# A change to a kernel

A Trainium2 kernel in raw Bass. Each change is traced through the code before it is run; then its result is given, and at the end why.

## The inputs

The reference program's inputs, by name, type and shape:

~~~text
x: float32 [4, 512, 128]
ctx_768: float32 [4, 154, 96]
mask_BxS_bf1: bool [4, 512]
mask_BxS2_bf1: bool [4, 154]
mask_BxS2_bk0: bool [4, 154]
g_xattn: float32 [4]
g_ffn: float32 [4]
L0_xattn_Wq: float32 [128, 128]
L0_xattn_Wk: float32 [96, 128]
L0_xattn_Wv: float32 [96, 128]
L0_xattn_W_film_in: float32 [128, 256]
L0_xattn_b_film_in: float32 [256]
L0_xattn_W_film_out: float32 [128, 256]
L0_xattn_b_film_out: float32 [256]
L0_xattn_g_norm_in: float32 [128]
L0_xattn_b_norm_in: float32 [128]
L0_xattn_g_norm_out: float32 [128]
L0_xattn_b_norm_out: float32 [128]
L0_xattn_g_ffn: float32 [128]
L0_xattn_b_ffn: float32 [128]
L0_xattn_W1: float32 [128, 512]
L0_xattn_b1: float32 [512]
L0_xattn_W2: float32 [512, 128]
L0_xattn_b2: float32 [128]
L0_xattn_log_dt: float32 [128]
L0_xattn_A_re: float32 [128, 64]
L0_xattn_A_im: float32 [128, 64]
L0_xattn_C_re: float32 [128, 64]
L0_xattn_C_im: float32 [128, 64]
L0_xattn_D_skip: float32 [128]
L0_xattn_mod_gate: float32 []
L0_ffn_weight: float32 [128, 128]
L0_ffn_ln_gamma: float32 [128]
L0_ffn_ln_beta: float32 [128]
L1_xattn_ln_x_g: float32 [96]
L1_xattn_ln_x_b: float32 [96]
L1_xattn_ln_l_g: float32 [128]
L1_xattn_ln_l_b: float32 [128]
L1_xattn_qn_g: float32 [64]
L1_xattn_kn_g: float32 [64]
L1_xattn_Wq: float32 [128, 128]
L1_xattn_Wkv: float32 [256, 96]
L1_xattn_Wlkv: float32 [256, 128]
L1_xattn_Wo: float32 [128, 128]
L1_xattn_bo: float32 [128]
L1_ffn_router_w: float32 [64, 128]
L1_ffn_correction_bias: float32 [64]
L1_ffn_up_w: float32 [64, 128, 64]
L1_ffn_down_w: float32 [64, 64, 128]
L1_ffn_shared_up_w: float32 [128, 256]
L1_ffn_shared_down_w: float32 [256, 128]
L2_xattn_Wq: float32 [128, 1024]
L2_xattn_Wk: float32 [96, 1024]
L2_xattn_Wv: float32 [96, 1024]
L2_xattn_Wo: float32 [1024, 128]
L2_xattn_bo: float32 [128]
L2_ffn_router_w: float32 [128, 64]
L2_ffn_shared_gate_w: float32 [128, 64]
L2_ffn_shared_up_w: float32 [128, 64]
L2_ffn_shared_down_w: float32 [64, 128]
L2_ffn_expert_gate_k: float32 [64, 128, 64]
L2_ffn_expert_up_k: float32 [64, 128, 64]
L2_ffn_expert_down_k: float32 [64, 64, 128]
L3_xattn_Wq: float32 [128, 1024]
L3_xattn_Wk: float32 [96, 1024]
L3_xattn_Wv: float32 [96, 1024]
L3_xattn_Wout: float32 [1024, 128]
L3_xattn_bout: float32 [128]
L3_ffn_Wg: float32 [128, 8]
L3_ffn_bg: float32 [8]
L3_ffn_W1: float32 [8, 128, 512]
L3_ffn_b1: float32 [8, 512]
L3_ffn_W2: float32 [8, 512, 128]
L3_ffn_b2: float32 [8, 128]
~~~

## The kernel

This version passes the check below. Parts that the changes do not touch are left out, as marked.

~~~python
import concourse.bass as bass
from concourse import mybir
from contextlib import ExitStack
FP32 = mybir.dt.float32
BF16 = mybir.dt.bfloat16
U8 = mybir.dt.uint8
ALU = mybir.AluOpType
ACT = mybir.ActivationFunctionType
AX = mybir.AxisListType
BATCH, SEQ, DIM = 4, 512, 128
KEYS, CDIM = 154, 96
PART = 128
TOKENS = BATCH * SEQ
TILES = TOKENS // PART
BLOCKS = TOKENS // 512
# ... lines 16 to 25 left out
class Chain:
    def __init__(self, eng, sem):
        self.eng, self.sem, self.n = eng, sem, 0
# ... lines 29 to 31 left out
    def wait(self):
        if self.n:
            self.eng.wait_ge(self.sem, self.n)
    def clear(self):
# ... lines 36 to 41 stand in the diff
            return ctx.enter_context(nc.sbuf_tensor(name, shape, dt))
        self.x = sb("x_tokens", [PART, TILES, DIM])
        self.xn = sb("x_norm", [PART, TILES, DIM])
# ... lines 45 to 50 left out
        self.semaphores = []
    def semaphore(self, nc, name):
        self.semaphores.append(nc.alloc_semaphore(name=name))
        return self.semaphores[-1]
    def clear_semaphores(self, nc):
        share = lambda n: self.semaphores[n::4]
# ... lines 57 to 73 left out
        for s in self.semaphores:
            nc.release_semaphore(s)
        self.semaphores = []
# ... lines 77 to 88 left out
def setup(nc, m, a):
    with ExitStack() as ctx:
        sem = lambda n: m.semaphore(nc, n)
# ... lines 92 to 136 left out
def norm(nc, m, name, src, eps, dst, turned_to=None, T_scale=None, T_bias=None):
    with ExitStack() as ctx:
        sb = lambda n, s: ctx.enter_context(nc.sbuf_tensor(f"{name}_{n}", s, FP32))
        sem = lambda n: m.semaphore(nc, f"{name}_{n}")
# ... lines 141 to 180 left out
    half = rest["half"]
# ... lines 182 to 193 left out
    def __init__(self, kind, layer, prefix, experts, norm_eps=1e-5):
        self.kind, self.layer, self.prefix, self.experts = kind, layer, prefix, experts
        self.hidden = 4096 // experts
        self.rows = PART
def moe(nc, m, a, mix):
    E, kind, p = mix.experts, mix.kind, mix.prefix
    CHUNKS, SLOTS = 32, 4
    TURNS = CHUNKS // SLOTS
    with ExitStack() as ctx:
        sb = lambda n, s, dt=FP32: ctx.enter_context(nc.sbuf_tensor(f"{p}_{n}", s, dt))
        sem = lambda n: m.semaphore(nc, f"{p}_{n}")
# ... lines 205 to 209 left out
        up = sb("up", [DIM, SLOTS, PART])
        up2 = sb("up2", [DIM, SLOTS, PART]) if kind == "swiglu" else None
        down = sb("down", [PART, SLOTS, DIM])
        bias = sb("hidden_bias", [PART, CHUNKS + SLOTS]) if kind == "gelu" else None
        bias_now = sb("hidden_bias_now", [PART, SLOTS]) if kind == "gelu" else None
# ... lines 215 to 221 left out
        w_in, w_used = [sem(f"w_in{j}") for j in range(SLOTS)], sem("w_used")
        h_ready, share_ready = sem("h_ready"), sem("share_ready")
        act_ready, act2_ready, hid_ready, hid_used = sem("act_ready"), sem("act2_ready"), sem("hid_ready"), sem("hid_used")
        first_h, first_act, first_used = sem("first_h"), sem("first_act"), sem("first_used")
        acc_kept, y_turned, x_added = sem("acc_kept"), sem("y_turned"), sem("x_added")
        first_in = sem("first_in")
        bias_set = sem("bias_set")
        LOADS = 3 if kind == "swiglu" else 2
        FIRST_LOADS = {"relu2": 2, "swiglu": 3, "gelu": 2}[kind]
        first_relu = sem("first_relu")
        def up_rows(c, turn, j):
            if kind == "relu2":
                return [a[p + "_up_w"][bass.ds(c * 2, 2)].rearrange("e h i -> h e i")]
            if kind == "swiglu":
# ... lines 236 to 238 left out
        if kind == "relu2":
            down_all = a[p + "_down_w"].rearrange("e i h -> (e i) h")
        elif kind == "swiglu":
# ... lines 242 to 244 left out
        SHARED = {"relu2": [PART, PART], "swiglu": [64], "gelu": []}[kind]
        if SHARED:
            s_up = sb("shared_up", [DIM, len(SHARED), SHARED[0]])
            s_up2 = sb("shared_up2", [DIM, 1, 64]) if kind == "swiglu" else None
            s_down = sb("shared_down", [SHARED[0], len(SHARED), DIM])
        else:
            s_down = sb("bias_down", [8, DIM])
        with nc.Block() as block:
            @block.sync
            def _(sp):
                if kind == "relu2":
                    sp.dma_start(s_up[:], a[p + "_shared_up_w"].rearrange("h (c i) -> h c i", i=PART)).then_inc(first_in, 16)
                    sp.dma_start(s_down[:], a[p + "_shared_down_w"].rearrange("(c i) h -> i c h", i=PART)).then_inc(first_in, 16)
                elif kind == "swiglu":
                    sp.dma_start(s_up[:, 0, :], a[p + "_shared_gate_w"]).then_inc(first_in, 16)
                    sp.dma_start(s_up2[:, 0, :], a[p + "_shared_up_w"]).then_inc(first_in, 16)
                    sp.dma_start(s_down[:, 0, :], a[p + "_shared_down_w"]).then_inc(first_in, 16)
                else:
                    sp.dma_start(s_down[:], a[p + "_b2"]).then_inc(first_in, 16)
                    sp.dma_start(bias[:, 0:CHUNKS], a[p + "_b1"]).then_inc(first_in, 16)
                def load(j, turn):
                    c = turn * SLOTS + j
                    for w, rows in zip((up, up2), up_rows(c, turn, j)):
                        sp.dma_start(w[:, j, :].rearrange("p (e i) -> p e i", e=rows.shape[1]), rows).then_inc(w_in[j], 16)
                    sp.dma_start(down[:, j, :], down_all[bass.ds(c * PART, PART), :]).then_inc(w_in[j], 16)
                for j in range(SLOTS):
# ... lines 271 to 284 stand in the diff
                        pe.matmul(ps_acc[:, t, :], s_down[:], share32[0:8, t * BLOCK:(t + 1) * BLOCK], start=True, stop=False,
                                  skip_group_check=True)
                else:
                    n = 0
                    for s, width in enumerate(SHARED):
                        for t in range(BLOCKS):
                            if n >= 2 or (kind == "swiglu" and n):
                                pe.wait_ge(first_act, n - 1 if kind == "relu2" else n)
                            rhs = m.xt[:, t * BLOCK:(t + 1) * BLOCK]
                            if kind == "relu2":
# ... lines 295 to 302 left out
                def products(it, k, ahead):
                    j, t = divmod(k, BLOCKS)
                    n = it * UNITS + k
                    rhs = m.xt[:, t * BLOCK:(t + 1) * BLOCK]
                    if t == 0:
# ... lines 308 to 324 stand in the diff
                                   start=True, stop=only)
                    if not only:
                        mm = pe.matmul(ps_m[:, k % 2, :], spread[0:64, at], share_low[:, t * BLOCK:(t + 1) * BLOCK],
                                       start=False, stop=True)
                    mm.then_inc(share_ready, 1)
                products(0, 0, 0)
                with pe.Fori(0, TURNS) as it:
                    for k in range(UNITS):
                        j, t = divmod(k, BLOCKS)
                        if k + 1 < UNITS:
# ... lines 335 to 341 stand in the diff
                for t in range(BLOCKS):
                    pe.wait_ge(acc_kept, t + 1)
                    if t >= 2:
                        pe.wait_ge(x_added, t - 1)
                    for at in range(PER_BLOCK):
                        i = t * PER_BLOCK + at
                        mm = pe.transpose(ps_h[:, t % 2, at * PART:(at + 1) * PART], y[:, i * PART:(i + 1) * PART], m.ident[:])
# ... lines 349 to 354 stand in the diff
                        act.wait_ge(first_h, n + 1)
                        if kind == "relu2":
                            nc.scalar.activation(act_a[:, n % 2, :], ps_h[:, n % 2, :], ACT.Relu).then_inc(first_relu, 1)
# ... lines 358 to 366 left out
                if kind == "relu2":
                    act.wait_ge(first_act, n)
                with act.Fori(0, TURNS) as it:
                    for k in range(UNITS):
# ... lines 371 to 387 stand in the diff
                                act.wait_ge(bias_set, it * SLOTS + j + 2)
# ... lines 389 to 398 stand in the diff
                        if n >= 2:
                            dve.wait_ge(first_used, n - 1)
# ... lines 401 to 403 left out
                elif kind == "relu2":
                    dve.wait_ge(first_used, 2 * BLOCKS)
                if kind == "gelu":
                    dve.memset(bias[:, CHUNKS:], 0.0).then_inc(bias_set, 1)
                    dve.wait_ge(first_in, 16 * FIRST_LOADS)
                    dve.wait_ge(bias_set, 1)
                    for j in range(SLOTS - 1):
                        dve.tensor_copy(bias_now[:, j:j + 1], bias[:, j:j + 1]).then_inc(bias_set, 1)
                    dve.tensor_copy(bias_now[:, SLOTS - 1:], bias[:, SLOTS - 1:SLOTS]).then_inc(bias_set, 1)
                with dve.Fori(0, TURNS) as it:
# ... lines 414 to 441 stand in the diff
                            j = k // BLOCKS
                            dve.tensor_scalar(bias_now[:, j:j + 1], bias[:, bass.ds(it * SLOTS + (SLOTS + j), 1)], 1.0, None,
                                              ALU.mult).then_inc(bias_set, 1)
                for t in range(BLOCKS):
                    dve.wait_ge(y_turned, t + 1)
                    rows = m.x[:, t * PER_BLOCK:(t + 1) * PER_BLOCK, :].rearrange("p t d -> p (t d)")
                    dve.scalar_tensor_tensor(rows, ps_h[:, t % 2, :], m.gate[:, LAYERS + mix.layer:LAYERS + mix.layer + 1],
                                             rows, ALU.mult, ALU.add).then_inc(x_added, 1)
def route(nc, m, a, mix, share, share_low, share32, spread):
    E, kind, p = mix.experts, mix.kind, mix.prefix
    ROWS = mix.rows
    with ExitStack() as ctx:
        sb = lambda n, s, dt=FP32: ctx.enter_context(nc.sbuf_tensor(f"{p}_r_{n}", s, dt))
        sem = lambda n: m.semaphore(nc, f"{p}_r_{n}")
# ... lines 456 to 464 left out
        half = sb("half", [PART, TILES, E], BF16)
# ... lines 466 to 472 left out
        rowsT = sb("router_rows", [64, DIM]) if kind == "relu2" else None
        with nc.Block() as block:
            @block.sync
            def _(sp):
                if kind == "relu2":
                    sp.dma_start(rowsT[:], a[p + "_router_w"]).then_inc(router_in, 16)
                    sp.dma_start(offset[:], a[p + "_correction_bias"].rearrange("(o e) -> o e", o=1).to_broadcast([PART, E])).then_inc(offset_in, 16)
                elif kind == "swiglu":
# ... lines 481 to 512 left out
            def _(pe):
                pe.wait_ge(router_in, 16)
                if kind == "relu2":
# ... lines 516 to 543 left out
            def _(dve):
# ... lines 545 to 566 left out
                if kind == "relu2":
# ... lines 568 to 593 left out
                elif kind == "swiglu":
# ... lines 595 to 643 left out
def attention_tables(nc, m, a, at, keysT, values):
    p, H, DH, G = at.prefix, at.heads, at.head_dim, at.G
    GROUPS = H // 4
    with ExitStack() as ctx:
        sb = lambda n, s: ctx.enter_context(nc.sbuf_tensor(f"{p}_pre_{n}", s, FP32))
        sem = lambda n: m.semaphore(nc, f"{p}_pre_{n}")
# ... lines 650 to 761 left out
def attention_tokens(nc, m, at, keysT, values):
    p, G, U = at.prefix, at.G, at.units
    TURNS, UNITS = TILES // 2, 2 * U
    WIDTH = UNIT // G
    with ExitStack() as ctx:
        sb = lambda n, s: ctx.enter_context(nc.sbuf_tensor(f"{p}_{n}", s, FP32))
        sem = lambda n: m.semaphore(nc, f"{p}_{n}")
# ... lines 769 to 779 left out
        tile_ready, s_ready, less_ready, prob_ready = sem("tile_ready"), sem("s_ready"), sem("less_ready"), sem("prob_ready")
        share_ready, scaled_ready, t_ready, t_kept = sem("share_ready"), sem("scaled_ready"), sem("t_ready"), sem("t_kept")
        pv_done, x_added = sem("pv_done"), sem("x_added")
        grouped = lambda v: v.rearrange("p (g k) -> p g k", g=G)
# ... lines 784 to 789 stand in the diff
                    half, u = divmod(k, U)
                    base = u * UNIT if G == 1 else (u * BATCH + turn // 2) * UNIT
                    if u == 0:
# ... lines 793 to 796 left out
                scores(0, 0)
                scores(0, 1)
                with pe.Fori(0, TURNS) as it:
# ... lines 800 to 806 stand in the diff
                            rows = PART if c < 4 else ULAST
                            out = ps_a[:, k % 2, c * PART:(c + 1) * PART] if c < 4 else ps_b[0:ULAST, 0:PART]
                            if G == 1:
# ... lines 810 to 812 left out
                        mm.then_inc(t_ready, 1)
                        pe.wait_ge(prob_ready, n + 1)
# ... lines 815 to 821 stand in the diff
                            v = values[0:rows, bass.ds(base + c, 1), :].rearrange("k o d -> k (o d)")
                            mm = pe.matmul(ps_o[:, 0:DIM], probT[0:rows, k % 2, c, :], v,
# ... lines 824 to 826 left out
            def _(act):
                with act.Fori(0, TURNS) as it:
                    for k in range(UNITS):
# ... lines 830 to 837 stand in the diff
                                                       bias=less[:, k % 2, g:g + 1], accum_out=total[:, k % 2, g:g + 1])
# ... lines 839 to 844 stand in the diff
                def maxima(n, k):
                    dve.wait_ge(s_ready, n + 1)
# ... lines 847 to 851 left out
                with dve.Fori(0, TURNS) as it:
                    for k in range(UNITS):
# ... lines 854 to 865 stand in the diff
                        if u == U - 1:
                            dve.wait_ge(pv_done, n + 1)
                            rows = m.x[:, bass.ds(it * 2 + half, 1), :].rearrange("p o d -> p (o d)")
                            dve.scalar_tensor_tensor(rows, ps_o[:, 0:DIM], m.gate[:, at.layer:at.layer + 1], rows,
# ... lines 870 to 879 stand in the diff
                                               ALU.mult).then_inc(scaled_ready, 1)
                        else:
                            pool.tensor_tensor(grouped(scaled[:, k % 2, :]), grouped(prob[:, k % 2, :]),
                                               share[:, k % 2, :].unsqueeze(2).to_broadcast([PART, G, WIDTH]),
                                               ALU.mult).then_inc(scaled_ready, 1)
# ... lines 885 to 901 left out
def latent_context(nc, m, a, kT, v, masked):
    R, N = CTX_CHUNK, 2 * BATCH
    with ExitStack() as ctx:
        sb = lambda n, s, dt=FP32: ctx.enter_context(nc.sbuf_tensor(f"latc_{n}", s, dt))
        sem = lambda n: m.semaphore(nc, f"latc_{n}")
# ... lines 907 to 993 left out
def latent_projections(nc, m, a, kT, v, qT, masked):
    with ExitStack() as ctx:
        sb = lambda n, s, dt=FP32: ctx.enter_context(nc.sbuf_tensor(f"latq_{n}", s, dt))
        sem = lambda n: m.semaphore(nc, f"latq_{n}")
# ... lines 998 to 1076 left out
def latent_tokens(nc, m, kT, v, qT, masked):
    U, TURNS, UNITS = 2, TILES // 2, 4
    keys = kT[:].rearrange("p b k -> p (b k)")
    with ExitStack() as ctx:
        sb = lambda n, s: ctx.enter_context(nc.sbuf_tensor(f"lata_{n}", s, FP32))
        sem = lambda n: m.semaphore(nc, f"lata_{n}")
# ... lines 1083 to 1090 left out
        names = ("tile_ready", "s_ready", "mask_added", "less_ready", "prob_ready", "share_ready", "t_ready", "t_kept", "pv_done", "o_kept")
        tile_ready, s_ready, mask_added, less_ready, prob_ready, share_ready, t_ready, t_kept, pv_done, o_kept = (sem(n) for n in names)
        CUT = [(c * PART, PART) for c in range(LAT_CHUNKS)] + [(SEQ, CTX_CHUNK), (SEQ + CTX_CHUNK, CTX_CHUNK)]
# ... lines 1094 to 1099 stand in the diff
                    half, u = divmod(k, U)
                    if u == 0:
                        pe.wait_ge(tile_ready, turn * 2 + half + 1)
# ... lines 1103 to 1108 left out
                with pe.Fori(0, TURNS) as it:
                    for k in range(UNITS):
                        n = it * UNITS + k
                        half, u = divmod(k, U)
                        pe.wait_ge(prob_ready, n + 1)
                        for c, (at, rows) in enumerate(CUT):
                            out = ps_a[:, k % 2, c * PART:(c + 1) * PART] if c < 4 else ps_b[0:rows, (c - 4) * PART:(c - 3) * PART]
                            mm = pe.transpose(out, prob[:, k % 2, at:at + rows], m.ident[:])
                        mm.then_inc(t_ready, 1)
# ... lines 1118 to 1124 stand in the diff
                        mm.then_inc(pv_done, 1)
            @block.scalar
            def _(act):
                with act.Fori(0, TURNS) as it:
# ... lines 1129 to 1140 stand in the diff
                def maxima(n, k, turn):
                    dve.wait_ge(s_ready, n + 1)
                    part = ps_s[:, k % 2, SEQ:L1_KEYS]
# ... lines 1144 to 1150 left out
                with dve.Fori(0, TURNS) as it:
                    for k in range(UNITS):
                        n = it * UNITS + k
# ... lines 1154 to 1171 stand in the diff
def latent_output(nc, m, a):
    with ExitStack() as ctx:
        sb = lambda n, s: ctx.enter_context(nc.sbuf_tensor(f"lato_{n}", s, FP32))
        sem = lambda n: m.semaphore(nc, f"lato_{n}")
        w, bias = sb("w", [DIM, DIM]), sb("bias", [PART, DIM])
        w_in, steps, turned, kept, y_ready, x_added = (sem(n) for n in ("w_in", "steps", "turned", "kept", "y_ready", "x_added"))
# ... lines 1178 to 1180 left out
        with nc.Block() as block:
# ... lines 1182 to 1204 left out
            def _(dve):
# ... lines 1206 to 1212 left out
                for t in range(BLOCKS):
                    rows = m.x[:, 4 * t:4 * t + 4, :].rearrange("p t d -> p (t d)")
                    dve.wait_ge(y_ready, t + 1)
                    dve.scalar_tensor_tensor(rows, ps_y[:, t, :], gate, rows, ALU.mult, ALU.add).then_inc(x_added, 1)
def ternary(nc, m, a):
    QB, EPS, ROUND = 128.0, 1e-5, 1.5 * 2.0 ** 23
    with ExitStack() as ctx:
        sb = lambda n, s: ctx.enter_context(nc.sbuf_tensor(f"tern_{n}", s, FP32))
        sem = lambda n: m.semaphore(nc, f"tern_{n}")
# ... lines 1222 to 1224 left out
        w_in, steps, rows_done, all_done, w_ready, x_ready, y_ready, x_added = (sem(n) for n in ("w_in", "steps", "rows_done", "all_done", "w_ready", "x_ready", "y_ready", "x_added"))
        ps_y = ctx.enter_context(nc.psum_tensor("tern_ps_y", [PART, 4, BLOCK], FP32))
        with nc.Block() as block:
# ... lines 1228 to 1238 left out
            def _(dve):
# ... lines 1240 to 1259 left out
                for t in range(BLOCKS):
                    rows = m.x[:, 4 * t:4 * t + 4, :].rearrange("p t d -> p (t d)")
                    dve.wait_ge(y_ready, t + 1)
                    dve.scalar_tensor_tensor(rows, ps_y[:, t, :], factor[:], rows, ALU.mult, ALU.add).then_inc(x_added, 1)
# ... lines 1264 to 1292 left out
def film_tables(nc, m, a, keysT, values, masked, weight):
    H = L0_HEADS
    with ExitStack() as ctx:
        sb = lambda n, s, dt=FP32: ctx.enter_context(nc.sbuf_tensor(f"filmt_{n}", s, dt))
        sem = lambda n: m.semaphore(nc, f"filmt_{n}")
# ... lines 1298 to 1374 left out
def film_tokens(nc, m, keysT, values, masked, weight, mod):
    H, W = L0_HEADS, L0_HEADS * KEYS
    keys = keysT[:].rearrange("p b k -> p (b k)")
    with ExitStack() as ctx:
        sb = lambda n, s: ctx.enter_context(nc.sbuf_tensor(f"filma_{n}", s, FP32))
        sem = lambda n: m.semaphore(nc, f"filma_{n}")
# ... lines 1381 to 1389 left out
        ps_f = ctx.enter_context(nc.psum_tensor("filma_ps_f", [PART, BLOCK], FP32))
        names = ("tile_ready", "s_ready", "s_kept", "steps", "top_ready", "e_ready", "share_ready", "left_ready", "prob_ready", "t_ready", "t_kept", "f_ready", "f_kept", "zeroed")
        tile_ready, s_ready, s_kept, steps, top_ready, e_ready, share_ready, left_ready, prob_ready, t_ready, t_kept, f_ready, f_kept, zeroed = (sem(n) for n in names)
# ... lines 1393 to 1398 stand in the diff
                    n = turn * 2 + h
                    pe.wait_ge(tile_ready, n + 1)
                    base = (turn // 2) * W
                    pe.matmul(ps_s[:, h, 0:BLOCK], tile_x[:, h, :], keys[:, bass.ds(base, BLOCK)], start=True, stop=True)
                    pe.matmul(ps_s[:, h, BLOCK:W], tile_x[:, h, :], keys[:, bass.ds(base + BLOCK, W - BLOCK)], start=True, stop=True).then_inc(s_ready, 1)
                scores(0, 0)
# ... lines 1405 to 1422 stand in the diff
                            mm = pe.matmul(ps_f[:], probT[0:rows, c, :], v[0:rows], start=(c == 0), stop=(c == 1))
# ... lines 1424 to 1438 stand in the diff
                            nc.scalar.activation(e_all[:, h, cols], score[:, h, cols], ACT.Exp, scale=L0_SCALE, bias=bias)
                            nc.scalar.activation(e_rest[:, h, cols], rest[:, h, cols], ACT.Exp, scale=L0_SCALE, bias=bias)
# ... lines 1441 to 1476 stand in the diff
                dve.memset(ps_f[:], 0.0).then_inc(zeroed, 1)
                dve.wait_ge(zeroed, 2)
                c = Chain(dve, steps)
                fetch(0, 0)
                fetch(1, 1)
                with dve.Fori(0, TILES // 2) as it:
# ... lines 1483 to 1493 stand in the diff
                                cols = slice(g * KEYS, (g + 1) * KEYS)
                                src = (score if r == 0 else rest)[:, h, cols]
                                c.did(dve.max(top[:, h, g, 8 * r:8 * r + 8], src))
# ... lines 1497 to 1509 left out
def state_kernel(nc, m, a, kernel_dram):
    S = STATES
    with ExitStack() as ctx:
        sb = lambda n, s, dt=FP32: ctx.enter_context(nc.sbuf_tensor(f"ssmk_{n}", s, dt))
        sem = lambda n: m.semaphore(nc, f"ssmk_{n}")
# ... lines 1515 to 1520 left out
        cosy, siny, half, th = sb("cosy", [PART, DIM]), sb("siny", [PART, DIM]), sb("half", [PART, DIM]), sb("th", [PART, DIM])
# ... lines 1522 to 1534 left out
        with nc.Block() as block:
# ... lines 1536 to 1570 left out
            def _(dve):
                c = Chain(dve, steps)
                step = lambda ins: (c.did(ins), c.wait())
                tt = lambda out, a0, a1, op: step(dve.tensor_tensor(out, a0, a1, op))
# ... lines 1575 to 1589 left out
                tt(dt_row[:], dt_row[:], two_n[:].bitcast(FP32), ALU.mult)
                dve.wait_ge(params_in, 32)
                step(dve.tensor_scalar(turns[:], ai, 1.0 / (2 * 3.141592653589793), None, ALU.mult))
                tt(turns[:], turns[:], dt_row[:], ALU.mult)
# ... lines 1594 to 1597 left out
                tt(cang[:], across(turns[:], COARSE), along(coarse_l, COARSE), ALU.mult)
                step(reduced(csin[:], coarse[:], cang[:], 0.0))
                reduced(ccos[:], coarse[:], cang[:], 0.25).then_inc(dve_ready, 1)
                tt(angle[:], across(turns[:], FINE), along(fine_l, FINE), ALU.mult)
# ... lines 1602 to 1606 left out
                tt(th[:], th[:], tmp[:], ALU.mult)
                step(dve.tensor_scalar(th[:], th[:], 2.0, None, ALU.mult))
                tt(wr[:], th[:], cosy[:], ALU.mult)
                tt(half[:], half[:], half[:], ALU.mult)
                step(dve.scalar_tensor_tensor(wr[:], half[:], -2.0, wr[:], ALU.mult, ALU.add))
                step(dve.scalar_tensor_tensor(wi[:], th[:], 1.0, siny[:], ALU.add, ALU.mult))
                tt(den[:], ar, ar, ALU.mult)
                tt(tmp[:], ai, ai, ALU.mult)
                tt(den[:], den[:], tmp[:], ALU.add)
                step(dve.reciprocal(den[:], den[:]))
                tt(qr[:], wr[:], ar, ALU.mult)
                tt(tmp[:], wi[:], ai, ALU.mult)
                tt(qr[:], qr[:], tmp[:], ALU.add)
                tt(qr[:], qr[:], den[:], ALU.mult)
                tt(qi[:], wi[:], ar, ALU.mult)
                tt(tmp[:], wr[:], ai, ALU.mult)
                tt(qi[:], qi[:], tmp[:], ALU.subtract)
                tt(qi[:], qi[:], den[:], ALU.mult)
                tt(wr[:], cr, qr[:], ALU.mult)
                tt(tmp[:], ci, qi[:], ALU.mult)
                tt(wr[:], wr[:], tmp[:], ALU.subtract)
                tt(wi[:], cr, qi[:], ALU.mult)
                tt(tmp[:], ci, qr[:], ALU.mult)
                tt(wi[:], wi[:], tmp[:], ALU.add)
# ... lines 1631 to 1636 left out
                tt(ccos[:], ccos[:], across(c1[:], COARSE), ALU.mult)
                tt(csin[:], csin[:], across(c2[:], COARSE), ALU.mult)
                tt(ccos[:], ccos[:], csin[:], ALU.add)
                tt(coarse[:], ccos[:], cmag[:], ALU.mult)
# ... lines 1641 to 1650 left out
def state_space(nc, m, a, kernel_dram, u, mod, z):
    with ExitStack() as ctx:
        sb = lambda n, s, dt=FP32: ctx.enter_context(nc.sbuf_tensor(f"conv_{n}", s, dt))
        sem = lambda n: m.semaphore(nc, f"conv_{n}")
# ... lines 1655 to 1766 left out
def feed_forward(nc, m, a, z):
    CH = 4
    with ExitStack() as ctx:
        sb = lambda n, s, dt=FP32: ctx.enter_context(nc.sbuf_tensor(f"ff_{n}", s, dt))
        sem = lambda n: m.semaphore(nc, f"ff_{n}")
# ... lines 1772 to 1777 left out
        UNITS = BLOCKS * CH
# ... lines 1779 to 1827 left out
def add_out(nc, m, z):
    with ExitStack() as ctx:
        steps = m.semaphore(nc, "addout_steps")
# ... lines 1831 to 1867 left out
L1_FFN = Mixture("relu2", 1, "L1_ffn", 64)
L2_FFN = Mixture("swiglu", 2, "L2_ffn", 64)
# ... lines 1870 to 1935 left out
    half = np.arange(SEQ) + 0.5
# ... lines 1937 to 1952 left out
~~~

## The check

Each version is built for the chip and then run in the instruction-level simulator with its race detector on. The run must end, and the outputs must be finite and agree with the reference within bounds. A version can fail by a data race, a semaphore race, a deadlock, NaN or inf, wrong values, a read of memory that it has not written, or a refusal by the build. The simulator fills memory that was never written with NaN and refuses most reads of bytes that still belong to an earlier tile.

## Change 1, to the kernel above

~~~diff
--- before.py
+++ after.py
@@ -36,6 +36,10 @@
         self.wait()
         self.eng.sem_clear(self.sem)
         self.n = 0
+START = 1
+def start(eng, *semaphores):
+    for s in semaphores:
+        eng.sem_inc(s, START)
 class Memory:
     def __init__(self, nc, ctx):
         def sb(name, shape, dt=FP32):
@@ -271,14 +275,15 @@
                     load(j, 0)
                 with sp.Fori(0, TURNS - 1) as it:
                     for j in range(SLOTS):
-                        sp.wait_ge(w_used, it * SLOTS + j + 1)
+                        sp.wait_ge(w_used, it * SLOTS + j + 1 + START)
                         load(j, it + 1)
-                sp.wait_ge(w_used, (TURNS - 1) * SLOTS + 1)
+                sp.wait_ge(w_used, (TURNS - 1) * SLOTS + 1 + START)
                 load(0, 0)
                 sp.wait_ge(w_in[0], 16 * LOADS * (TURNS + 1))
             UNITS = SLOTS * BLOCKS
             @block.tensor
             def _(pe):
+                start(pe, hid_used, w_used)
                 pe.wait_ge(first_in, 16 * FIRST_LOADS)
                 if kind == "gelu":
                     for t in range(BLOCKS):
@@ -308,17 +313,17 @@
                         pe.wait_ge(w_in[j], (it + 1) * (16 * LOADS))
                     if kind == "swiglu":
                         if ahead != 0:
-                            pe.wait_ge(act_ready, n)
+                            pe.wait_ge(act_ready, n + START)
                         pe.matmul(ps_h[:, 0, :], up[:, j, :], rhs, start=True, stop=True).then_inc(h_ready, 1)
                         if ahead != 0:
-                            pe.wait_ge(act2_ready, n)
+                            pe.wait_ge(act2_ready, n + START)
                         pe.matmul(ps_h[:, 1, :], up2[:, j, :], rhs, start=True, stop=True).then_inc(h_ready, 1)
                     else:
                         if ahead != 0:
-                            pe.wait_ge(act_ready, n - 1)
+                            pe.wait_ge(act_ready, n - 1 + START)
                         pe.matmul(ps_h[:, k % 2, :], up[:, j, :], rhs, start=True, stop=True).then_inc(h_ready, 1)
                     if ahead != 0:
-                        pe.wait_ge(hid_ready, n - 1)
+                        pe.wait_ge(hid_ready, n - 1 + START)
                     at = bass.ds((it * SLOTS + j) * PART, PART)
                     only = E != 64
                     mm = pe.matmul(ps_m[:, k % 2, :], spread[:, at], share[:, t * BLOCK:(t + 1) * BLOCK],
@@ -335,7 +340,7 @@
                             products(it, k + 1, 1)
                         else:
                             products(it + 1, 0, 1)
-                        pe.wait_ge(hid_ready, it * UNITS + k + 1)
+                        pe.wait_ge(hid_ready, it * UNITS + k + 1 + START)
                         mm = pe.matmul(ps_acc[:, t, :], down[:, j, :], hidden[:, k % 2, :], start=False, stop=False,
                                        skip_group_check=True)
                         mm.then_inc(w_used if t == BLOCKS - 1 else hid_used, 1)
@@ -349,6 +354,7 @@
                     mm.then_inc(y_turned, 1)
             @block.scalar
             def _(act):
+                start(act, act_ready, *([act2_ready] if kind == "relu2" else []))
                 n = 0
                 for s, width in enumerate(SHARED):
                     for t in range(BLOCKS):
@@ -371,17 +377,17 @@
                         n = it * UNITS + k
                         if kind == "swiglu":
                             act.wait_ge(h_ready, it * (2 * UNITS) + 2 * k + 1)
-                            act.wait_ge(act2_ready, it * UNITS + max(k - 1, 0))
+                            act.wait_ge(act2_ready, it * UNITS + max(k - 1, 0) + START)
                             nc.scalar.activation(act_a[:, k % 2, :], ps_h[:, 0, :], ACT.Silu).then_inc(act_ready, 1)
                         elif kind == "relu2":
-                            act.wait_ge(act2_ready, it * UNITS + max(k - 1, 0))
+                            act.wait_ge(act2_ready, it * UNITS + max(k - 1, 0) + START)
                             act.wait_ge(h_ready, n + 1)
                             nc.scalar.activation(act_a[:, k % 2, :], ps_h[:, k % 2, :], ACT.Relu).then_inc(act_ready, 1)
-                            act.wait_ge(act_ready, n + 1)
-                            act.wait_ge(hid_ready, it * UNITS + max(k - 1, 0))
+                            act.wait_ge(act_ready, n + 1 + START)
+                            act.wait_ge(hid_ready, it * UNITS + max(k - 1, 0) + START)
                             nc.scalar.activation(act_b[:, k % 2, :], act_a[:, k % 2, :], ACT.Square).then_inc(act2_ready, 1)
                         else:
-                            act.wait_ge(hid_ready, it * UNITS + max(k - 1, 0))
+                            act.wait_ge(hid_ready, it * UNITS + max(k - 1, 0) + START)
                             act.wait_ge(h_ready, n + 1)
                             j = k // BLOCKS
                             if k % BLOCKS == 0:
@@ -389,10 +395,11 @@
                             nc.scalar.activation(act_b[:, k % 2, :], ps_h[:, k % 2, :], ACT.Gelu,
                                                  bias=bias_now[:, j:j + 1]).then_inc(act_ready, 1)
                 for t in range(BLOCKS):
-                    act.wait_ge(w_used, CHUNKS)
+                    act.wait_ge(w_used, CHUNKS + START)
                     nc.scalar.activation(y[:, t * BLOCK:(t + 1) * BLOCK], ps_acc[:, t, :], ACT.Copy).then_inc(acc_kept, 1)
             @block.vector
             def _(dve):
+                start(dve, hid_ready, *([act2_ready] if kind == "swiglu" else []))
                 if kind == "swiglu":
                     for n in range(BLOCKS):
                         dve.wait_ge(first_relu, n + 1)
@@ -414,28 +421,28 @@
                     for k in range(UNITS):
                         n = it * UNITS + k
                         if kind == "swiglu":
-                            dve.wait_ge(act_ready, n + 1)
+                            dve.wait_ge(act_ready, n + 1 + START)
                             dve.wait_ge(h_ready, it * (2 * UNITS) + 2 * k + 2)
-                            dve.wait_ge(hid_ready, it * UNITS + max(k - 1, 0))
+                            dve.wait_ge(hid_ready, it * UNITS + max(k - 1, 0) + START)
                             dve.tensor_tensor(act_b[:, k % 2, :], act_a[:, k % 2, :], ps_h[:, 1, :],
                                               ALU.mult).then_inc(act2_ready, 1)
-                            dve.wait_ge(act2_ready, n + 1)
+                            dve.wait_ge(act2_ready, n + 1 + START)
                         elif kind == "relu2":
-                            dve.wait_ge(act2_ready, n + 1)
+                            dve.wait_ge(act2_ready, n + 1 + START)
                         else:
-                            dve.wait_ge(act_ready, n + 1)
+                            dve.wait_ge(act_ready, n + 1 + START)
                         dve.wait_ge(share_ready, n + 1)
                         before = k - 2
                         if before >= 0:
                             tj, tt = divmod(before, BLOCKS)
                             if tt == BLOCKS - 1:
-                                dve.wait_ge(w_used, it * SLOTS + tj + 1)
+                                dve.wait_ge(w_used, it * SLOTS + tj + 1 + START)
                             else:
-                                dve.wait_ge(hid_used, it * (UNITS - SLOTS) + tj * (BLOCKS - 1) + tt + 1)
+                                dve.wait_ge(hid_used, it * (UNITS - SLOTS) + tj * (BLOCKS - 1) + tt + 1 + START)
                         elif k == 0:
-                            dve.wait_ge(hid_used, it * (UNITS - SLOTS))
+                            dve.wait_ge(hid_used, it * (UNITS - SLOTS) + START)
                         else:
-                            dve.wait_ge(w_used, it * SLOTS)
+                            dve.wait_ge(w_used, it * SLOTS + START)
                         dve.tensor_tensor(hidden[:, k % 2, :], act_b[:, k % 2, :], ps_m[:, k % 2, :],
                                           ALU.mult).then_inc(hid_ready, 1)
                         if kind == "gelu" and k % BLOCKS == BLOCKS - 1:
@@ -784,6 +791,7 @@
         with nc.Block() as block:
             @block.tensor
             def _(pe):
+                start(pe, t_ready)
                 def scores(turn, k):
                     if k >= UNITS:
                         turn, k = turn + 1, k - UNITS
@@ -800,7 +808,7 @@
                     for k in range(UNITS):
                         n = it * UNITS + k
                         half, u = divmod(k, U)
-                        pe.wait_ge(scaled_ready, n + 1)
+                        pe.wait_ge(scaled_ready, n + 1 + START)
                         if G == 1:
                             pe.wait_ge(prob_ready, n + 1)
                         for c in range(UCHUNKS):
@@ -815,7 +823,7 @@
                         scores(it, k + 2)
                         pe.wait_ge(t_kept, it * (2 * UNITS) + (2 * k + 2))
                         if u == 0:
-                            pe.wait_ge(x_added, it * 2 + half)
+                            pe.wait_ge(x_added, it * 2 + half + START)
                         base = u * UCHUNKS if G == 1 else (u * BATCH + it // 2) * UCHUNKS
                         for c in range(UCHUNKS):
                             rows = PART if c < 4 else ULAST
@@ -830,8 +838,8 @@
                         n = it * UNITS + k
                         act.wait_ge(less_ready, n + 1)
                         if G == 1:
-                            act.wait_ge(t_ready, it * UNITS + max(k - 1, 0))
-                        act.wait_ge(scaled_ready, it * UNITS + max(k - 1, 0))
+                            act.wait_ge(t_ready, it * UNITS + max(k - 1, 0) + START)
+                        act.wait_ge(scaled_ready, it * UNITS + max(k - 1, 0) + START)
                         for g in range(G):
                             cols = slice(g * WIDTH, (g + 1) * WIDTH)
                             ins = nc.scalar.activation(prob[:, k % 2, cols], ps_s[:, k % 2, cols], ACT.Exp,
@@ -839,6 +847,7 @@
                         ins.then_inc(prob_ready, 1)
             @block.vector
             def _(dve):
+                start(dve, x_added)
                 def fetch(tile, half):
                     dve.tensor_scalar(tile_x[:, half, :], m.xt[:, bass.ds(tile * PART, PART)], 1.0, None,
                                       ALU.mult).then_inc(tile_ready, 1)
@@ -854,12 +863,12 @@
                         n = it * UNITS + k
                         half, u = divmod(k, U)
                         dve.wait_ge(prob_ready, n + 1)
-                        dve.wait_ge(scaled_ready, it * UNITS + max(k - 1, 0))
+                        dve.wait_ge(scaled_ready, it * UNITS + max(k - 1, 0) + START)
                         dve.reciprocal(share[:, k % 2, :], total[:, k % 2, :]).then_inc(share_ready, 1)
                         if u == U - 1:
                             dve.wait_ge(s_ready, n + 1)
                             fetch(it * 2 + 2 + half, half)
-                        dve.wait_ge(t_ready, n + 1)
+                        dve.wait_ge(t_ready, n + 1 + START)
                         dve.tensor_copy(probT[:, k % 2, 0:4, :], ps_a[:, k % 2, :].rearrange("p (c t) -> p c t", c=4)).then_inc(t_kept, 1)
                         dve.tensor_copy(probT[0:ULAST, k % 2, 4, :], ps_b[0:ULAST, 0:PART]).then_inc(t_kept, 1)
                         maxima(n + 2, k)
@@ -870,10 +879,11 @@
                                                      ALU.mult, ALU.add).then_inc(x_added, 1)
             @block.gpsimd
             def _(pool):
+                start(pool, scaled_ready)
                 with pool.Fori(0, TURNS) as it:
                     for k in range(UNITS):
                         n = it * UNITS + k
-                        pool.wait_ge(t_ready, it * UNITS + max(k - 1, 0))
+                        pool.wait_ge(t_ready, it * UNITS + max(k - 1, 0) + START)
                         pool.wait_ge(share_ready, n + 1)
                         if G == 1:
                             pool.tensor_tensor(scaled[:, k % 2, :], m.ident[:], share[:, k % 2, :].to_broadcast([PART, PART]),
@@ -1094,6 +1104,7 @@
         with nc.Block() as block:
             @block.tensor
             def _(pe):
+                start(pe, t_ready)
                 def scores(turn, k):
                     if k >= UNITS:
                         turn, k = turn + 1, k - UNITS
@@ -1118,7 +1129,7 @@
                         scores(it, k + 2)
                         pe.wait_ge(t_kept, it * (2 * UNITS) + (2 * k + 2))
                         if u == 0:
-                            pe.wait_ge(o_kept, it * 4 + 2 * half)
+                            pe.wait_ge(o_kept, it * 4 + 2 * half + START)
                         for c, (at, rows) in enumerate(CUT):
                             values = v[0:rows, bass.ds((it // 2) * 6 + c, 1), u * 64:(u + 1) * 64].rearrange("k o d -> k (o d)")
                             mm = pe.matmul(ps_o[:, u * 64:(u + 1) * 64], probT[0:rows, k % 2, c, :], values, start=(c == 0), stop=(c == 5))
@@ -1129,12 +1140,13 @@
                     for k in range(UNITS):
                         n = it * UNITS + k
                         act.wait_ge(less_ready, n + 1)
-                        act.wait_ge(t_ready, it * UNITS + max(k - 1, 0))
-                        act.wait_ge(share_ready, it * UNITS + max(k - 1, 0))
+                        act.wait_ge(t_ready, it * UNITS + max(k - 1, 0) + START)
+                        act.wait_ge(share_ready, it * UNITS + max(k - 1, 0) + START)
                         nc.scalar.activation(prob[:, k % 2, :], ps_s[:, k % 2, 0:L1_KEYS], ACT.Exp, bias=less[:, k % 2:k % 2 + 1],
                                              accum_out=total[:, k % 2:k % 2 + 1]).then_inc(prob_ready, 1)
             @block.vector
             def _(dve):
+                start(dve, o_kept, share_ready)
                 def fetch(tile, half):
                     dve.tensor_scalar(tile_q[:, half, :, :].rearrange("p h t -> p (h t)"), qT[:, bass.ds(tile * (2 * PART), 2 * PART)],
                                       1.0, None, ALU.mult).then_inc(tile_ready, 1)
@@ -1154,18 +1166,18 @@
                         half, u = divmod(k, U)
                         dve.wait_ge(prob_ready, n + 1)
                         if u == 0:
-                            dve.wait_ge(o_kept, it * 4 + 2 * half)
+                            dve.wait_ge(o_kept, it * 4 + 2 * half + START)
                         dve.reciprocal(share[:, k % 2:k % 2 + 1], total[:, k % 2:k % 2 + 1]).then_inc(share_ready, 1)
                         if u == U - 1:
                             dve.wait_ge(s_ready, n + 1)
                             fetch(it * 2 + 2 + half, half)
-                        dve.wait_ge(t_ready, n + 1)
+                        dve.wait_ge(t_ready, n + 1 + START)
                         dve.tensor_copy(probT[:, k % 2, 0:4, :], ps_a[:, k % 2, :].rearrange("p (c t) -> p c t", c=4)).then_inc(t_kept, 1)
                         dve.tensor_copy(probT[0:CTX_CHUNK, k % 2, 4:6, :], ps_b[0:CTX_CHUNK, 0:2 * PART].rearrange("p (c t) -> p c t", c=2)).then_inc(t_kept, 1)
                         maxima(n + 2, k, it if k < 2 else it + 1)
                         if u == U - 1:
                             dve.wait_ge(pv_done, n + 1)
-                            dve.wait_ge(share_ready, n + 1)
+                            dve.wait_ge(share_ready, n + 1 + START)
                             for h in range(2):
                                 out = m.xn[:, bass.ds(it * 2 + half, 1), h * 64:(h + 1) * 64].rearrange("p o d -> p (o d)")
                                 dve.tensor_scalar(out, ps_o[:, h * 64:(h + 1) * 64], share[:, h:h + 1], None, ALU.mult).then_inc(o_kept, 1)
@@ -1393,6 +1405,7 @@
         with nc.Block() as block:
             @block.tensor
             def _(pe):
+                start(pe, f_ready, t_ready)
                 def scores(turn, h):
                     if h >= 2:
                         turn, h = turn + 1, h - 2
@@ -1405,18 +1418,18 @@
                 with pe.Fori(0, TILES // 2) as it:
                     for h in range(2):
                         n = it * 2 + h
-                        pe.wait_ge(s_kept, n)
+                        pe.wait_ge(s_kept, n + START)
                         scores(it, h + 1)
-                        pe.wait_ge(prob_ready, n + 2)
-                        pe.wait_ge(t_kept, n)
+                        pe.wait_ge(prob_ready, n + 2 + START)
+                        pe.wait_ge(t_kept, n + START)
                         for c in range(2):
                             for g in range(H):
                                 cols = slice(g * KEYS + c * CTX_CHUNK, g * KEYS + (c + 1) * CTX_CHUNK)
                                 mm = pe.matmul(ps_t[0:CTX_CHUNK, c * PART:(c + 1) * PART], prob[:, h, cols], m.ident[:],
                                                start=(g == 0), stop=(g == H - 1))
                         mm.then_inc(t_ready, 1)
-                        pe.wait_ge(t_kept, n + 1)
-                        pe.wait_ge(f_kept, n + 1)
+                        pe.wait_ge(t_kept, n + 1 + START)
+                        pe.wait_ge(f_kept, n + 1 + START)
                         for c in range(2):
                             v = values[:, bass.ds((it // 2) * 2 + c, 1), :].rearrange("k o n -> k (o n)")
                             rows = CTX_CHUNK + 1 - c
@@ -1424,15 +1437,16 @@
                         mm.then_inc(f_ready, 1)
             @block.scalar
             def _(act):
+                start(act, t_kept, e_ready)
                 act.wait_ge(zeroed, 2)
                 nc.scalar.activation(e_top[:, 0, 0:1], total[:, 0, 0:1], ACT.Exp).then_inc(e_ready, 1)
                 with act.Fori(0, TILES // 2) as it:
                     for h in range(2):
                         n = it * 2 + h
                         act.wait_ge(top_ready, n + 1)
-                        act.wait_ge(prob_ready, n)
-                        act.wait_ge(share_ready, n)
-                        act.wait_ge(e_ready, n + 1)
+                        act.wait_ge(prob_ready, n + START)
+                        act.wait_ge(share_ready, n + START)
+                        act.wait_ge(e_ready, n + 1 + START)
                         for g in range(H):
                             cols = slice(g * KEYS, (g + 1) * KEYS)
                             bias = less[:, h, g:g + 1]
@@ -1441,36 +1455,38 @@
                             ins = nc.scalar.activation(e_top[:, g, :], top[:, h, g, :], ACT.Exp, scale=L0_SCALE, bias=bias,
                                                        accum_out=total[:, h, g:g + 1])
                         ins.then_inc(e_ready, 1)
-                        act.wait_ge(t_ready, n + 1)
-                        act.wait_ge(f_ready, n)
+                        act.wait_ge(t_ready, n + 1 + START)
+                        act.wait_ge(f_ready, n + START)
                         nc.scalar.activation(probT[0:CTX_CHUNK, :, :].rearrange("k c t -> k (c t)"), ps_t[0:CTX_CHUNK, 0:2 * PART],
                                              ACT.Copy).then_inc(t_kept, 1)
             @block.gpsimd
             def _(pool):
+                start(pool, prob_ready)
                 pool.memset(probT[:], 1.0).then_inc(prob_ready, 1)
                 with pool.Fori(0, TILES // 2) as it:
                     for h in range(2):
                         n = it * 2 + h
-                        pool.wait_ge(t_ready, it * 2)
-                        pool.wait_ge(e_ready, n + 2)
+                        pool.wait_ge(t_ready, it * 2 + START)
+                        pool.wait_ge(e_ready, n + 2 + START)
                         pool.tensor_tensor(prob[:, h, :], e_all[:, h, :], e_rest[:, h, :], ALU.subtract).then_inc(left_ready, 1)
                         pool.wait_ge(left_ready, n + 1)
-                        pool.wait_ge(share_ready, n + 2)
+                        pool.wait_ge(share_ready, n + 2 + START)
                         p3 = prob[:, h, :].rearrange("p (g k) -> p g k", g=H)
                         pool.tensor_tensor(p3, p3, share[:, h, :].unsqueeze(2).to_broadcast([PART, H, KEYS]), ALU.mult).then_inc(prob_ready, 1)
             @block.vector
             def _(dve):
+                start(dve, s_kept, share_ready, f_kept)
                 def fetch(tile, half):
                     dve.tensor_scalar(tile_x[:, half, :], m.xt[:, bass.ds(tile * PART, PART)], 1.0, None, ALU.mult).then_inc(tile_ready, 1)
                 def use_sums(n, h):
-                    dve.wait_ge(e_ready, n + 1)
-                    dve.wait_ge(prob_ready, n)
+                    dve.wait_ge(e_ready, n + 1 + START)
+                    dve.wait_ge(prob_ready, n + START)
                     c.did(dve.reciprocal(share[:, h, :], total[:, h, :]))
                     c.wait()
                     dve.tensor_tensor(share[:, h, :], share[:, h, :], weight[:, bass.ds(n, 1)].to_broadcast([PART, H]),
                                       ALU.mult).then_inc(share_ready, 1)
                 def store(n):
-                    dve.wait_ge(f_ready, n)
+                    dve.wait_ge(f_ready, n + START)
                     dve.tensor_scalar(mod[:, bass.ds(n, 1), :].rearrange("p o n -> p (o n)"), ps_f[:], 1.0, None,
                                       ALU.mult).then_inc(f_kept, 1)
                 dve.memset(total[:], 1.0).then_inc(zeroed, 1)
@@ -1483,11 +1499,11 @@
                     for h in range(2):
                         n = it * 2 + h
                         dve.wait_ge(s_ready, n + 1)
-                        dve.wait_ge(e_ready, n)
+                        dve.wait_ge(e_ready, n + START)
                         s3 = score[:, h, :].rearrange("p (g k) -> p g k", g=H)
                         dve.tensor_tensor(s3, ps_s[:, h, 0:W].rearrange("p (g k) -> p g k", g=H),
                                           masked[:, bass.ds(it // 2, 1), :].to_broadcast([PART, H, KEYS]), ALU.add).then_inc(s_kept, 1)
-                        dve.wait_ge(s_kept, n + 1)
+                        dve.wait_ge(s_kept, n + 1 + START)
                         fetch(n + 2, h)
                         for r in range(TOP // 8):
                             for g in range(H):
~~~

### Trace

1. Hunks in order.
 - Helper: `START = 1` and `start(eng, *semaphores)`, which issues `eng.sem_inc(s, START)`.
 - moe, sync: three `w_used` waits gain START.
 - moe, tensor: starts `hid_used, w_used`; waits on act_ready, act2_ready and hid_ready gain START.
 - moe, scalar: starts act_ready, plus act2_ready for relu2; waits on act2_ready, act_ready, hid_ready and w_used gain START.
 - moe, vector: starts hid_ready, plus act2_ready for swiglu; waits on act_ready, act2_ready, hid_ready, w_used and hid_used gain START.
 - attention_tokens: pe starts t_ready, dve x_added, pool scaled_ready; their waits are raised.
 - latent_tokens: pe starts t_ready, dve o_kept and share_ready; waits raised.
 - film_tokens: pe starts f_ready, t_ready; act t_kept, e_ready; pool prob_ready; dve s_kept, share_ready, f_kept; waits raised.
 No buffer, bank, shape or data index changes.

2. Does every started semaphore in moe get its start on the engine that later increments it? `mm.then_inc(w_used if t == BLOCKS - 1 else hid_used, 1)` is pe. act_ready is incremented by activations in all kinds. act2_ready is incremented by `ACT.Square` on act for relu2 and by the dve multiply for swiglu, and the conditional starts match. gelu neither increments nor waits on act2_ready, and neither list starts it. hid_ready is incremented by dve. All agree.

3. moe, pe and relu2/gelu. `products(0, 0, 0)` makes no act_ready or hid_ready wait. At it=0, k=0 the call products(0, 1, 1) has n=1: act_ready >= 0+1 and hid_ready >= 0+1, met by the starts alone. Then hid_ready >= 0+0+1+1 = 2 needs the start and dve's first product. With n=2: act_ready >= 2 is the start plus activation 0, the reader of ps_h slot 0. Last trip it=7, k=15 calls products(8, 0, 1), n=128: act_ready >= 128 is 127 activations plus 1, available since activation 126 has run. The final hid_ready >= 129 is all 128 products plus 1. Same meaning as before.

4. moe, swiglu. At n=1, act_ready >= 2 protects bank 0 until Silu 0 has read it; act2_ready >= 2 protects bank 1 until dve's multiply 0. In act, act2_ready >= max(k-1,0)+1 is 1 at k=0 and k=1, 2 at k=2: multiply 0 has then read act_a slot 0. dve waits act_ready >= n+2, act activation n+1 counts plus start. `h_ready` is not started and its waits keep 2k+1 and 2k+2, correct.

5. moe, relu2 on act: act_ready >= n+2 after its own Relu n, so the Square still waits for the Relu's completion rather than for queue position. hid_ready is raised likewise. gelu's `bias_set` is not started and is unchanged, including `it * SLOTS + j + 2`.

6. w_used and hid_used. k=0, it=0: hid_used >= 1, start. k=1: w_used >= 1, start. k=2: tj=0, tt=0, hid_used >= 2, the first accumulate plus start, freeing hidden slot 0. k=5: before=3, w_used >= 2. Turn 1, k=0: hid_used >= 13, twelve plus one. sync: it=0, j=0 waits w_used >= 2, so `up[:, 0]` is not overwritten before its last use; the last is 29+1 = 30. act's drain waits 32+1 = 33, all of `CHUNKS`. Had this one stayed 32, y would copy a partial sum, but the line reads `CHUNKS + START`. No printed wait is left at the old value.

7. attention_tokens. t_ready is waited on by act (G == 1), dve and pool; all carry START. scaled_ready is waited on by pe, act and dve; all carry it. x_added by pe: `it * 2 + half + START`. At k=0 act needs scaled_ready >= 1, which pool's start supplies before its loop, so no cycle forms. dve at n=0 needs t_ready >= 2: start plus the first transposes. `share_ready`, prob_ready, t_kept and pv_done are not started here and keep their values. It is tempting to read prob_ready as started, since film does so, but the pool start here lists only scaled_ready.

8. latent_tokens. Here share_ready is started and both its waits, act's max(k-1,0)+START and dve's n+1+START, are raised. o_kept: pe and dve both `it * 4 + 2 * half + START`; third tile, it=1, half=0: 5 = four stores plus start. t_ready in act and dve raised. pe's prob_ready >= n+1 is unstarted. Consistent.

9. film_tokens, with extra real increments. e_ready: start 1, dummy activation 2, iteration 0 makes 3. act n=0 waits >= 2, the dummy done; pool n=0 waits >= 3, act iteration 0 done. dve's `wait_ge(e_ready, n + START)` at n=2 is 3, so iteration 0 has read top slot 0. prob_ready: start 1, memset 2, pool product 0 makes 3; pe waits 0+2+1 = 3, and act at n=2 waits 3. So START cannot be mistaken for the probT memset. share_ready: pool waits 3 at n=0; before it was 2, so two real increments are still needed. The calls of use_sums are in left-out lines, but its own waits and increments are printed and shifted together.

10. film, remainder. s_kept: pe n=0 waits 1, dve n+2 after its add. t_ready: act n+2, pool it*2+1. t_kept: pe 1 then 2. f_ready: act n+1, store n+1. f_kept: pe n+2. left_ready, top_ready, s_ready, zeroed and tile_ready are unstarted and unchanged. At last n=15: pe t_kept >= 17, sixteen copies plus start.

11. Can a sem_inc make a wait ambiguous? The Trainium skill's PSUM page says semaphore operations run on the sequencer and do not signal completion of earlier engine work. Each start stands first in its engine's stream, before any instruction that increments the same semaphore, and signals no data. Hence every value above 1 counts the same completions as before, from one engine.

12. Could a start fall before the clear of a reused semaphore? `clear_semaphores` lines 57 to 73 are left out. Sync's DMAs to `first_in` already increment with no wait at block start, yet that alone says little about pe. The barrier is unseen, and the printed lines show no early entry.

13. New names: START and start are module level, before use; `start=True` in matmul is a keyword and shadows nothing. Every started semaphore is bound before the block. Lines 1497 to 1509 and similar may hold waits, unseen; every printed one is matched.

14. Weighing: the printed counts shift uniformly and no cycle or early release appears. The riskiest place is film's e_ready/prob_ready, which combine a start with a dummy increment; `pool.wait_ge(e_ready, n + 2 + START)` and `pe.wait_ge(prob_ready, n + 2 + START)` close it. The residual risk is a semaphore race with the unseen clearing. The forecast is a pass.

Verdict before the run: it passes the check (chance of passing: 88 in 100).

### Result

The version passed the check.

## Why change 1 passed

A near version failed with a semaphore race:

~~~text
SemaphoreRace: DVE (I-9299) waits for semaphore $145 filma_e_ready >= 1, which can be met by Pool (I-862) (incremented it to 1) and also by Activation (I-801) (incremented it to 2): on hardware the wait may pass after either.
~~~

From that version to this one (the hunks that bear on the fault; 12 others are left out):

~~~diff
--- before.py
+++ after.py
@@ -1432,4 +1438,5 @@
             @block.scalar
             def _(act):
+                start(act, t_kept, e_ready)
                 act.wait_ge(zeroed, 2)
                 nc.scalar.activation(e_top[:, 0, 0:1], total[:, 0, 0:1], ACT.Exp).then_inc(e_ready, 1)
@@ -1455,5 +1462,5 @@
             @block.gpsimd
             def _(pool):
-                start(pool, s_kept, t_kept, prob_ready, share_ready, f_ready, e_ready, t_ready, f_kept)
+                start(pool, prob_ready)
                 pool.memset(probT[:], 1.0).then_inc(prob_ready, 1)
                 with pool.Fori(0, TILES // 2) as it:
~~~

Adding one to every wait of a started semaphore is safe if the added increment cannot trade places with a counted one. The riskiest semaphore is film's `e_ready`. Besides the start it takes an extra increment from the warm-up activation on `e_top[:, 0, 0:1]`, which waits only for `zeroed`.

In the near version Pool issued the start of `e_ready` while Activation issued the warm-up, and nothing ordered the two. The message shows DVE's wait for `filma_e_ready >= 1` met by Pool's increment to 1 or by Activation's to 2. That value fits `dve.wait_ge(e_ready, n + START)` at n=0.

Here `start(act, t_kept, e_ready)` stands ahead of the warm-up on Activation, and the activations that count also run there. `start(pool, prob_ready)` no longer touches `e_ready`, so value 1 has one source. The other printed starts follow the same pattern: pe for `f_ready, t_ready`, dve for `s_kept, share_ready, f_kept`, Pool for `prob_ready`, and in moe `act2_ready` moves between act and dve with the kind.

The deciding rule comes from the message: a wait must not be satisfiable by an increment that it did not count and that is ordered neither after the wait nor after the increments that it counted. The start placement comes from the code. Whether the near version would go wrong on a chip is not run; the wait at n=0 guards no earlier iteration.

The trace in hindsight. The forecast was right. Step 11 decided it: each start stands first on the engine that later increments the semaphore, so every later value counts "from one engine". Step 2 checked this by kind in moe, and step 9 recounted the hardest case, `e_ready` at 1, 2, 3. Recounted values 30, 33, 128, 129, 5 and 17 all agree with the code. Step 1 miscounts: the moe sync body raises two `w_used` waits, `it * SLOTS + j + 1 + START` and `(TURNS - 1) * SLOTS + 1 + START`, not three; the forecast did not rest on that count. Step 12 rested on the left-out lines of `clear_semaphores`; the pass settles for the simulator that no start raced a clear. Steps 9 and 13 left the calls of `use_sums` and lines 1497 to 1509 unseen; the pass shows no fault there in the simulator.

To carry over. When a change pre-increments semaphores and raises their waits by the same amount, check for each semaphore that no later increment can meet a wait in place of the pre-increment, as holds when the pre-increment is issued on the engine that makes its later increments and ahead of them, especially where a warm-up instruction also increments it.
